# Cross-attention followed by a two-choice mixture-of-experts feed-forward layer

A Trainium2 kernel in raw Bass, and a series of changes to it. Each change is traced through the code, then its result is given.

The attention stage runs 16 batches of 256 tokens: SyncE loads inputs, VectorE and GpSimd make the layer-norm statistics and split queries and keys into a high part and a rest, and TensorE stacks those parts through 0/1 pick matrices into `scores` before computing attention scores. Rows for each token's two chosen experts are scattered into the DRAM buffer `disp`. The expert stage takes each expert's region as one `first` tile of 128 rows and then as many `rest` tiles of 256 rows as the count in `tiles` asks for, with three rotating weight stages. TensorE forms gate, up and down products, ScalarE and VectorE evacuate them, and GpSimd adds the weighted rows to `out` by indirect DMA. Semaphores with running counts, held in registers where the tile count is known only at run time, order all engines.

## The inputs

The reference program's inputs, by name, type and shape:

~~~text
x: float32 [16, 256, 256]
ctx_1024: float32 [16, 256, 256]
g_xattn: float32 [1]
g_ffn: float32 [1]
L0_xattn_w_q: float32 [256, 256]
L0_xattn_b_q: float32 [256]
L0_xattn_w_k: float32 [256, 256]
L0_xattn_b_k: float32 [256]
L0_xattn_w_v: float32 [256, 256]
L0_xattn_b_v: float32 [256]
L0_xattn_w_o: float32 [256, 256]
L0_xattn_b_o: float32 [256]
L0_ffn_conf_w: float32 [8, 256]
L0_ffn_conf_b: float32 [8]
L0_ffn_gate_w: float32 [8, 1024, 256]
L0_ffn_up_w: float32 [8, 1024, 256]
L0_ffn_down_w: float32 [8, 256, 1024]
L0_ffn_wealth: float32 [8]
~~~

## The kernel

This version passes the check below. Parts that the changes do not touch are left out, as marked.

~~~python
import concourse.bass as bass
from concourse import mybir
from contextlib import ExitStack
BATCHES, SEQ, D = 16, 256, 256
HEADS, DK = 16, 16
EXPERTS, INNER = 8, 1024
P = 128
TOKENS = BATCHES * SEQ
HC = D // P
QT = SEQ // P
SLOT = 32
GROUPS = HEADS * SLOT // P
HPG = P // SLOT
STACK = 64
HPP = P // STACK
HPAIRS = HEADS // HPP
SHIFT = 3 * DK
TILE = 256
TT = TILE // P
FIRST = P
REGION = TOKENS + TILE
STAGES = 3
ROW = 272
COMB = D
TOKCOL = D + EXPERTS
NFIRST, NCONST = 6, 13
BLOCKS = P // DK // HPP
MISC = 3
IC = INNER // P
PAIRS = IC // 2
WCOLS = 3 * HC * INNER
EPS = 1e-5
FAR = -3.0e38
# ... lines 34 to 36 left out
ALU = mybir.AluOpType
ACT = mybir.ActivationFunctionType
AX = mybir.AxisListType
def build_program(nc, x, ctxT, wq, wk, wv, wo, bq, bk, bv, bo, confT, conf_b, wealth, g_attn, g_ffn,
                  gate_T, up_T, down_T, ident, tri, expert_row, expert_no, token_no, ones_at, pick_rows, pad_rows, out):
    disp = nc.dram_tensor("dispatched", [EXPERTS * REGION, ROW], fp32, kind="Internal").ap()
    with ExitStack() as keep:
        def sb(stack, name, shape, dt=fp32):
            return stack.enter_context(nc.sbuf_tensor(name, shape, dt))
        def sem(name):
            return keep.enter_context(nc.semaphore(name))
# ... lines 48 to 57 left out
        def load_third(eng, e, n, to):
            of = (gate_T, up_T, down_T)[n][e]
            eng.dma_start(to[:, n * third:(n + 1) * third], of).then_inc(s_stage[e % STAGES][n], 16)
# ... lines 61 to 65 left out
    def __init__(self, eng, name, seen):
        self.eng, self.seen, self.register = eng, seen, eng.alloc_register(name)
    def wait_ge(self, semaphore, value):
        if not isinstance(value, int):
            self.eng.reg_mov(self.register, value)
            value = self.register
        self.eng.wait_ge(*self.seen)
        self.eng.wait_ge(semaphore, value)
def attention_stage(nc, sb_in, sem, load_third, stage, disp, out, x, ctxT, wq, wk, wv, wo,
                    bq, bk, bv, bo, confT, conf_b, wealth, g_attn, g_ffn, ident, tri,
                    expert_row, expert_no, token_no, ones_at, pick_rows, pad_rows, idn, pads, s_padded, counts, tiles):
    with ExitStack() as own:
        def sb(name, shape, dt=fp32):
            return sb_in(own, name, shape, dt)
# ... lines 80 to 107 left out
        rstd2 = sb("rstd2", [P, QT])
        shift2 = sb("shift2", [P, QT])
        xn = sb("xn", [P, QT, D])
        xT = sb("xT", [P, HC, SEQ])
        dense = {what: sb(f"{what}_dense", [P, HC, SEQ]) for what in "QK"}
        high = {what: sb(f"{what}_high", [P, HC, SEQ], f32r) for what in "QK"}
        rest = {what: sb(f"{what}_rest", [P, HC, SEQ], f32r) for what in "QK"}
        q = [sb(f"queries{i}", [P, HPAIRS, SEQ], f32r) for i in range(2)]
        k = [sb(f"keys{i}", [P, HPAIRS, SEQ], f32r) for i in range(2)]
        picks = {what: sb(f"picks_{what}", [P, QT, P], f32r) for what in ("Q high", "Q rest", "K high", "K rest")}
        ones_row = sb("ones_row", [P, 1])
        max_neg = sb("max_neg", [P, QT, HEADS])
        max_rows = sb("max_rows", [HEADS, SEQ], f32r)
        v = [sb(f"values{i}", [P, QT, HEADS, SLOT]) for i in range(2)]
        probs = [sb(f"probs{i}", [P, HPG, QT, SEQ]) for i in range(2)]
        oS = sb("oS", [P, GROUPS, SEQ])
        rsum = sb("rsum", [P, QT, HEADS])
        on = sb("on", [P, QT, D])
        oT = sb("oT", [P, HC, SEQ])
# ... lines 127 to 150 left out
        scores = own.enter_context(nc.psum_tensor("scores", [P, HPP * QT, SEQ], fp32))
        maxps = own.enter_context(nc.psum_tensor("maxps", [P, 2, QT, SEQ], fp32))
        pv = own.enter_context(nc.psum_tensor("pv", [P, 512], fp32))
        misc = own.enter_context(nc.psum_tensor("misc", [P, MISC, 2, 256], fp32))
# ... lines 155 to 162 left out
        AHEAD, NEXT, LATE = ["K", "TX", "Q"], ["V", "MT"], ["RK"]
        BACK = ["TO0", "TO1", "TN", "WO", "TX2", "LG"]
        FULL = ["V", "TO0", "TO1", "K", "TX", "TN", "WO", "RK", "Q", "TX2", "MT", "LG"]
        class Use:
            def __init__(self, order, before, rounds=None):
                self.order, self.before = order, before
                self.phase, self.rounds = (before % MISC, before // MISC) if rounds is None else (0, rounds)
# ... lines 170 to 172 left out
            def bank(self, what):
                return misc[:, self.place(what)[0]]
            def freed(self, what):
                return misc_read[self.place(what)[0]]
# ... lines 177 to 180 left out
            def written(self, eng, what):
                eng.wait_ge(s["misc_written"], self.before + (self.order.index(what) + 1))
            def read(self, eng, what):
                n, uses = self.place(what)
                eng.wait_ge(misc_read[n], uses + 1)
        UNITS = ["S0", "S1", "S2", "S3", "S4", "K0", "S5", "S6", "S7", "K1", "Q0", "Q1"]
        STACKS = ["K0", "K1", "Q0", "Q1"]
# ... lines 188 to 193 left out
        def first_stack_unit(b, what):
            return b * len(STACKS) + STACKS.index(what)
        def after_all(use):
            return use.before + len(use.order)
        PRO0 = Use(["TX", "K", "Q"], 0)
        PRO1 = Use(["V", "TX", "K", "Q", "MT"], after_all(PRO0))
        def without(*parts):
            return [n for n in FULL if not any(n in part for part in parts)]
# ... lines 202 to 210 left out
        EPILOGUE = Use(without(AHEAD, NEXT), after_all(ITER15))
        EPILOGUE2 = Use(LATE + ["COUNT"], after_all(EPILOGUE))
        def over_batches(eng, body):
            body(0, 0, ITER0, True, True, False, False)
            body(1, 1, ITER1, True, True, True, False)
# ... lines 216 to 220 left out
        def of_batch(b, t):
            return x_all[:, bass.ds(b, 1), t, :].rearrange("p o d -> p (o d)")
        def is_first(b):
            return isinstance(b, int) and b == 0
# ... lines 225 to 233 left out
        def pad_experts(eng, experts):
            eng.wait_ge(s["pads_loaded"], 16)
            eng.wait_ge(s["counted"], 1)
            for e in experts:
                n = eng.value_load(counts[0:1, e:e + 1], min_val=0, max_val=TOKENS)
                eng.dma_start(disp[bass.ds(n + e * REGION, TILE)].rearrange("(t p) d -> p t d", p=P),
                              pads[:].unsqueeze(1).to_broadcast([P, TT, ROW])).then_inc(s_padded[min(e, 1)], 16)
        block = own.enter_context(nc.Block())
        @block.sync
        def _(sp):
            def load_x(b, loaded="x_loaded"):
                sp.dma_start(x_all[:, b], x[b].rearrange("(t p) d -> p t d", p=P)).then_inc(s[loaded], 16)
            def load(of_all, name):
                for to, of in of_all:
                    sp.dma_start(to, of).then_inc(s[name], 16)
            def load_ctx(b, par):
                if not is_first(b):
                    sp.wait_ge(s["ctx_loaded"], b * 16)
                sp.dma_start(cT[par][:], ctxT[bass.ds(b, 1)].rearrange("o (c p) s -> p (o c) s", p=P)).then_inc(s["ctx_loaded"], 16)
            load_x(0)
            first = ((idn[:], ident), (wk_s[:], wk.rearrange("(c p) n -> p c n", p=P)), (bk_s[:], bk),
                     (wq_s[:], wq.rearrange("(c p) n -> p c n", p=P)), (bq_s[:], bq), (ones_row[:], ones_at))
            assert len(first) == NFIRST
            load(first[:1], "first_loaded")
            load_ctx(0, 0)
            load(first[1:], "first_loaded")
            load(((probs[0][:, :, 0, :], pick_rows),), "picks_loaded")
            load_ctx(1, 1)
            sp.wait_ge(s["x_loaded"], 16)
            load_x(1)
            consts = ((wv_s[:], wv.rearrange("(c p) n -> p c n", p=P)), (bv_s[:], bv),
                      (gates[:, 0:1], g_attn), (gates[:, 1:2], g_ffn), (bo_s[:], bo),
                      (wo_s[:], wo.rearrange("(c p) n -> p c n", p=P)),
                      (conf_s[:], confT.rearrange("(c p) n -> p c n", p=P)), (cb_s[:], conf_b),
                      (wealth_s[:], wealth), (eoff[:], expert_row), (eno[:], expert_no),
                      (tri_s[:], tri), (tok[:], token_no))
            assert len(consts) == NCONST
            load(consts, "consts_loaded")
            load(((pads[:], pad_rows),), "pads_loaded")
            def store_shift(b, par, use):
                use.read(sp, "MT")
                for u in range(HPP):
                    row_ = u * STACK + SHIFT
                    sp.dma_start(q[par][row_:row_ + 1].bitcast(fp32), max_rows[u * HPAIRS:(u + 1) * HPAIRS].bitcast(fp32)).then_inc(s["shifted"], 16)
            for b in range(2, BATCHES):
                load_x(b, "x_rest_loaded")
            store_shift(0, 0, PRO1)
            sp.wait_ge(s["pads_loaded"], 16)
            sp.dma_start(out[TOKENS:], pads[:, 0:D]).then_inc(s["pads_stored"], 16)
            def store_residual(b, use):
                use.read(sp, "WO")
                sp.dma_start(out[bass.ds(b * SEQ, SEQ)].rearrange("(t p) d -> p t d", p=P),
                             x_all[:, bass.ds(b, 1)].rearrange("p o t d -> p (o t) d")).then_inc(s["x2_stored"], 16)
            def body(b, par, use, ahead, nxt, back, late):
                if ahead:
                    sp.wait_ge(s["misc_written"], use.before)
                    load_ctx(b + 2, par)
                if back:
                    store_residual(b - 1, use)
                if nxt:
                    store_shift(b + 1, 1 - par, use)
            over_batches(sp, body)
            store_residual(BATCHES - 1, EPILOGUE)
            pad_experts(sp, range(0, EXPERTS, 2))
            sp.wait_ge(s["x2_stored"], 16 * BATCHES)
            sp.wait_ge(s["pads_stored"], 16)
        @block.tensor
        def _(pe):
            mm = nc.tensor.matmul
            def turn(source, what, use):
                use.free(pe, what)
                for t in range(QT):
# ... lines 306 to 308 left out
            def turn_x(b, use):
                pe.wait_ge(s["ln_done"], b * QT + QT)
                turn(xn, "TX", use)
            def project(weights, source, what, use):
                use.free(pe, what)
                for o in range(HC):
# ... lines 315 to 320 left out
            def project_k(b, par, use):
                pe.wait_ge(s["ctx_loaded"], b * 16 + 16)
                project(wk_s, cT[par], "K", use)
            def project_v(par, use):
# ... lines 325 to 327 left out
                        last = mm(use.bank("V")[:, t, :], cT[par][:, c, t * P:(t + 1) * P], wv_s[:, c, :], start=c == 0, stop=c == HC - 1)
                last.then_inc(s["misc_written"], 1)
            def write_unit(n):
                if not (isinstance(n, int) and n == 0):
                    pe.wait_ge(s["unit_read"], n)
            def stack(b, what, c, n):
                if c == 0:
                    pe.wait_ge(s["q_split" if what == "Q" else "k_split"], b + 1)
                write_unit(n)
                for i in range(QT):
                    for part, source in (("high", high), ("rest", rest)):
                        for half in range(HPP):
                            r = slice(half * STACK, (half + 1) * STACK)
                            last = mm(scores[:, half * QT + i, :], picks[f"{what} {part}"][r, i, :], source[what][r, c, :],
                                      start=part == "high", stop=part == "rest")
                last.then_inc(s["unit_written"], 1)
            def max_scores(b, par, pair, units):
                if pair == 0:
                    pe.wait_ge(s["unit_read"], units)
                if not (is_first(b) and pair == 0):
                    pe.wait_ge(s["max_taken"], b * HPAIRS + pair)
                for t in range(QT):
                    for u in range(HPP):
                        r = slice(u * STACK, u * STACK + SHIFT)
                        last = mm(maxps[:, u, t, :], q[par][r, pair, t * P:(t + 1) * P], k[par][r, pair, :], start=True, stop=True)
                last.then_inc(s["max_scored"], 1)
# ... lines 354 to 359 left out
            def score(b, par, pair):
                if pair == 0:
                    pe.wait_ge(s["shifted"], b * (16 * HPP) + 16 * HPP)
                write_unit(unit(b, f"S{pair}"))
                for t in range(QT):
# ... lines 365 to 405 left out
            def ranks(b, use):
# ... lines 407 to 413 left out
                last.then_inc(s["misc_written"], 1)
            pe.wait_ge(s["first_loaded"], 16 * NFIRST)
            turn_x(0, PRO0)
            project_k(0, 0, PRO0)
# ... lines 418 to 435 left out
            turn_maxima(0, PRO1)
            def body(b, par, use, ahead, nxt, back, late):
                def max_of_next(pair):
                    if nxt:
# ... lines 440 to 574 left out
            def body(b, par, use, ahead, nxt, back, late):
                def stack_ahead(what):
                    if ahead:
                        read_stack(par, what[0], int(what[1]), unit(b, what))
                if ahead:
                    norm_x(b + 2)
                exps(b, 0)
                exps(b, 1)
                if ahead:
                    read_k(b + 2, use)
                    read_whole(xT[:], "TX", use)
                exps(b, 2)
                if back:
                    read_whole(oT[:], "TN", use)
                read_pv(b, 0)
                exps(b, 3)
                exps(b, 4)
                if late:
                    second_weight(b - 2)
                stack_ahead("K0")
                read_pv(b, 1)
                exps(b, 5)
                if ahead:
                    read_q(b + 2, use)
                exps(b, 6)
                if back:
                    norm_x2(b - 1, 1 - par)
                read_pv(b, 2)
                exps(b, 7)
                if back:
                    read_whole(x2T[:], "TX2", use)
                stack_ahead("K1")
                read_pv(b, 3)
                stack_ahead("Q0")
                if back:
                    sigmoid(use)
                stack_ahead("Q1")
# ... lines 612 to 620 left out
        def _(dve):
            V = nc.vector
# ... lines 623 to 626 left out
            def stats_x(b):
                if isinstance(b, int) and b < 2:
                    dve.wait_ge(s["x_loaded"], b * 16 + 16)
                else:
                    dve.wait_ge(s["x_rest_loaded"], 16 * (BATCHES - 2))
                if not is_first(b):
                    alone.wait_ge(s["ln_stats"], b)
                link = chain(alone, "ln_chain", QT, b)
                for t in range(QT):
                    link(V.bn_stats(stats[:, t, :], of_batch(b, t)))
                if not is_first(b):
                    alone.wait_ge(s["ln_done"], b * QT)
                for t in range(QT):
                    last = V.bn_aggr(mv[:, t, :], stats[:, t, :])
                last.then_inc(s["ln_stats"], 1)
            def norm_heads(b, t, use):
                use.written(dve, f"TO{t}")
                heads = use.bank(f"TO{t}")[:].rearrange("p a (h c) -> p (a h) c", c=SLOT)
                V.reciprocal(rsum[:, t, :], heads[:, :, DK]).then_inc(s["sums_inverted"], 1)
                dve.wait_ge(s["sums_inverted"], b * QT + (t + 1))
                V.tensor_tensor(on[:, t, :].rearrange("p (h d) -> p h d", d=DK), heads[:, :, 0:DK],
                                rsum[:, t, :].unsqueeze(2).to_broadcast([P, HEADS, DK]), ALU.mult).then_inc(use.freed(f"TO{t}"), 1)
            def residual(b, use):
                use.written(dve, "WO")
# ... lines 651 to 669 left out
            def maxima(b, pair):
                dve.wait_ge(s["max_scored"], b * HPAIRS + (pair + 1))
                to = max_neg[:].rearrange("p t (u n) -> p u t n", u=HPP)[:, :, :, pair]
                V.tensor_reduce(to, maxps[:], AX.X, ALU.max, negate=True).then_inc(s["max_taken"], 1)
            def read_maxima(b, use):
                use.written(dve, "MT")
                if not is_first(b):
                    dve.wait_ge(s["shifted"], b * (16 * HPP))
                V.tensor_copy(max_rows[:], use.bank("MT")[0:HEADS, 0, :]).then_inc(use.freed("MT"), 1)
            def read_logits(b, use):
# ... lines 680 to 724 left out
                link(V.tensor_tensor(c8[:], m2[:], spread(w2), ALU.mult))
                dve.wait_ge(s["rows_chain"], b * 14 + 14)
                V.tensor_tensor(row[par][:, :, COMB:COMB + EXPERTS], t8[:], c8[:], ALU.add).then_inc(s["rows_ready"], 1)
            def rest_part(b, what):
                dve.wait_ge(s["high_chain"], b * 2 + (1 if what == "K" else 2))
                V.tensor_tensor(rest[what][:], dense[what][:], high[what][:].bitcast(fp32),
                                ALU.subtract).then_inc(s["q_split" if what == "Q" else "k_split"], 1)
            stats_x(0)
            dve.wait_ge(s["picks_loaded"], 16)
            for n, what in enumerate("QK"):
                for m, part in enumerate(("high", "rest")):
                    last = V.tensor_copy(picks[f"{what} {part}"][:], probs[0][:, 2 * n + m, 0, :].rearrange("p (i c) -> p i c", i=QT))
            last.then_inc(s["picks_ready"], 1)
            stats_x(1)
            V.memset(v[0][:], 1.0)
            V.memset(v[1][:], 1.0)
            V.memset(macc[:].bitcast(fp32), 0.0)
            rest_part(0, "K")
            for rows in row:
                V.memset(rows[:, :, D:], 0.0)
            rest_part(0, "Q")
# ... lines 746 to 757 left out
            read_maxima(0, PRO1)
            def body(b, par, use, ahead, nxt, back, late):
                def max_of_next(pair):
                    if nxt:
                        maxima(b + 1, pair)
                if ahead:
                    stats_x(b + 2)
                if nxt:
                    read_v(1 - par, use)
                max_of_next(0)
                if back:
                    norm_heads(b - 1, 0, use)
                max_of_next(1)
                if back:
                    norm_heads(b - 1, 1, use)
                max_of_next(2)
                if late:
                    first_choice(b - 2)
                max_of_next(3)
                if late:
                    second_choice(b - 2)
                if back:
                    residual(b - 1, use)
                max_of_next(4)
                if late:
                    positions(b - 2, par, use)
                max_of_next(5)
                max_of_next(6)
                max_of_next(7)
                if nxt:
                    read_maxima(b + 1, use)
                if back:
                    read_logits(b - 1, use)
# ... lines 791 to 805 left out
            link(V.tensor_scalar(tiles[:], EPILOGUE2.bank("COUNT")[:, 0, 0:EXPERTS], float(TILE - 1 - FIRST), None, ALU.add))
            V.tensor_single_scalar(tiles[:], tiles[:], TILE.bit_length() - 1, ALU.arith_shift_right).then_inc(s["counted"], 1)
            dve.wait_ge(s["counted"], 1)
        @block.gpsimd
        def _(pool):
            G = nc.gpsimd
            alone = Alone(pool, "pool_awaited", (s["half_made"], 1))
            def scale_of(b, name, stats_ready, mv_, rstd_, shift_, done):
                alone.wait_ge(s[stats_ready], b + 1)
                link = chain(alone, name, 3, b)
                link(G.tensor_scalar(rstd_[:], mv_[:, :, 1], EPS, None, ALU.add))
                link(G.tensor_tensor(rstd_[:], rstd_[:], minus_half[:], ALU.pow))
                link(G.tensor_tensor(shift_[:], mv_[:, :, 0], rstd_[:], ALU.mult))
                G.tensor_scalar(shift_[:], shift_[:], -1.0, None, ALU.mult).then_inc(s[done], 1)
            def scale_x(b):
                scale_of(b, "scale_chain", "ln_stats", mv, rstd, shift, "ln_scaled")
            def add_bias(b):
                pool.wait_ge(s["ln_done"], b * QT + QT)
                xb = x_all[:, bass.ds(b, 1)].rearrange("p o t d -> p (o t) d")
                G.tensor_tensor(xb, xb, bo_s[:].unsqueeze(1).to_broadcast([P, QT, D]), ALU.add).then_inc(s["bias_added"], 1)
            def split(b, what, use, units):
                use.read(alone, what)
                if not is_first(b):
                    alone.wait_ge(s["unit_written"], units)
                G.tensor_copy(high[what][:], dense[what][:]).then_inc(s["high_chain"], 1)
                alone.wait_ge(s["high_chain"], b * 2 + (1 if what == "K" else 2))
                G.tensor_tensor(rest[what][:], dense[what][:], high[what][:].bitcast(fp32),
                                ALU.subtract).then_inc(s["q_split" if what == "Q" else "k_split"], 1)
            def scatter(b, par):
                alone.wait_ge(s["rows_ready"], b + 1)
                for t in range(QT):
                    for c in range(2):
                        pool.indirect_dma_start(disp, bass.IndirectOffsetOnAxis(posi[:, c, t:t + 1], axis=0),
                                                row[par][:, t, :], None).then_inc(s["scattered"], 16)
            G.memset(minus_half[:], -0.5).then_inc(s["half_made"], 1)
            pool.wait_ge(s["half_made"], 1)
            scale_x(0)
            scale_x(1)
            pool.wait_ge(s["first_loaded"], 16 * NFIRST)
            pool.wait_ge(s["ctx_loaded"], 32)
            for n in range(3):
                load_third(pool, 0, n, stage)
            pool.wait_ge(s["consts_loaded"], 16 * NCONST)
            pool.wait_ge(s["consts_made"], 2)
            G.tensor_scalar(bo_s[:], bo_s[:], tg[:, 0:1], None, ALU.mult).then_inc(s["values_made"], 1)
            pool.wait_ge(s["values_made"], 1)
            add_bias(0)
            add_bias(1)
            def body(b, par, use, ahead, nxt, back, late):
                if ahead:
                    scale_x(b + 2)
                    split(b + 2, "K", use, units_before(b) + (UNITS.index("K1") + 1 - len(UNITS)))
                if back:
                    scale_of(b - 1, "scale2_chain", "ln2_stats", mv2, rstd2, shift2, "ln2_scaled")
                if ahead:
                    split(b + 2, "Q", use, units_before(b))
                if late:
                    scatter(b - 2, par)
                if ahead:
                    add_bias(b + 2)
# ... lines 866 to 868 left out
            scatter(BATCHES - 1, (BATCHES - 1) % 2)
            pool.wait_ge(s["scattered"], BATCHES * 16 * 2 * QT)
def expert_stage(nc, sb_in, sem, load_third, disp, out, idn, tiles, stage, s_stage, s_hi, s_split, s_padded):
    with ExitStack() as own:
        def sb(name, shape, dt=fp32):
            return sb_in(own, name, shape, dt)
# ... lines 875 to 892 left out
        turned = own.enter_context(nc.psum_tensor("turned", [P, HC, TILE], fp32))
        gate = [own.enter_context(nc.psum_tensor(f"gate{i}", [P, 2, TILE], fp32)) for i in range(2)]
        up = [own.enter_context(nc.psum_tensor(f"up{i}", [P, 2, TILE], fp32)) for i in range(2)]
        down = [own.enter_context(nc.psum_tensor(f"down{i}", [P, 512], fp32)) for i in range(TT)]
        flip = own.enter_context(nc.psum_tensor("flip", [P, IC // 2, FIRST], fp32))
# ... lines 898 to 915 left out
        HALVES = [(0, 0), (1, 0), (0, 1), (1, 1), (2, 0), (2, 1)]
        def part(n, half):
            start = n * third + half * (third // 2)
            return slice(start, start + third // 2)
        def weights(of, mat):
            return of[:, mat * third:(mat + 1) * third].rearrange("p (c n) -> p c n", c=IC if mat == 2 else HC)
        def wait_stage(eng, e, n):
            eng.wait_ge(s_stage[e % STAGES][n], 16 * (e // STAGES + 1))
        def over_tiles(eng, name, first, rest, before_rest=None):
            r = eng.alloc_register(name)
            eng.reg_mov(r, 0)
            for e in range(EXPERTS):
                before = None if e == 0 else eng.snap(r)
                first(e, before, 0 if e == 0 else before + e)
                count = eng.value_load(tiles[0:1, e:e + 1], min_val=0, max_val=TOKENS // TILE)
                with eng.If(count > 0):
                    if before_rest:
                        before_rest(e)
                    with eng.Fori(0, count) as j:
                        done = eng.snap(r)
                        rest(e, j, done, done + (e + 1))
                        eng.reg_add(r, r, 1)
            return eng.snap(r)
        def over_tiles_hinted(eng, name, first, rest, before_rest):
            r = eng.alloc_register(name)
            has_rest = eng.alloc_register(name + "_has_rest")
            eng.reg_mov(r, 0)
            for e in range(EXPERTS):
                before = None if e == 0 else eng.snap(r)
                count = eng.value_load(tiles[0:1, e:e + 1], min_val=0, max_val=TOKENS // TILE)
                eng.reg_alu(has_rest, count, 1, op=ALU.min)
                to_branch = eng.mark_branch_hint_location(hint=has_rest)
                first(e, before, 0 if e == 0 else before + e)
                body, end = f"{name}_rest_{e}", f"{name}_end_{e}"
                eng.br_lt(count, 1, on_true=end, on_false=body).branch_hint(to_branch)
                with nc.body(body, valid_engines=[eng.engine]):
                    before_rest(e)
                    with eng.Fori(0, count) as j:
                        done = eng.snap(r)
                        rest(e, j, done, done + (e + 1))
                        eng.reg_add(r, r, 1)
                nc.switch_bb(end)
            return eng.snap(r)
        def is_zero(n):
            return isinstance(n, int) and n == 0
        block = own.enter_context(nc.Block())
        @block.sync
        def _(sp):
            def load_rows(first_row):
                sp.dma_start(xg[:], disp[bass.ds(first_row, TILE)].rearrange("(t p) d -> p t d", p=P)).then_inc(s_rows, 16)
            def first(e, r, n):
                if not is_zero(n):
                    sp.wait_ge(s_noted, n)
                if e < 2:
                    sp.wait_ge(s_padded[e], 16 if e == 0 else 16 * (EXPERTS - 1))
                load_rows(e * REGION)
            def rest(e, j, r, n):
                sp.wait_ge(s_noted, n)
                load_rows(j * TILE + (e * REGION + FIRST))
            done = over_tiles(sp, "sp_count", first, rest)
            sp.wait_ge(s_noted, done + EXPERTS)
            load_rows(0)
        @block.tensor
        def _(pe):
            mm = nc.tensor.matmul
            def turn_rows(after_load):
                pe.wait_ge(s_rows, after_load)
                for t in range(TT):
                    for c in range(HC):
                        last = nc.tensor.transpose(turned[:, c, t * P:(t + 1) * P], xg[:, t, c * P:(c + 1) * P], idn[:])
                last.then_inc(s_turned, 1)
# ... lines 987 to 996 left out
            def contract(pair, r_before, n):
# ... lines 998 to 1005 left out
                if pair == PAIRS - 1:
                    last.then_inc(s_down, 1)
            def rest(e, j, r, n):
                pe.wait_ge(s_xlo, n + 1)
                gate_up(0, n)
                gate_up(1, n)
                gate_up(2, n)
                contract(0, r, n)
                gate_up(3, n)
                contract(1, r, n)
                turn_rows(n * 16 + 32)
                contract(2, r, n)
                contract(3, r, n)
            def before_rest(e):
                for n in range(3):
                    pe.wait_ge(s_split[n], 2 * (e + 1))
# ... lines 1022 to 1039 left out
            def first_contract(e, half, pieces):
                pe.wait_ge(s_flipped, 2 * e + half + 1)
                w = weights(stages[e % STAGES], 2)
                for i in pieces:
                    at = half * (IC // 2) + i
                    last = mm(down[0][:, 0:D], hT[half][:, i, :], w[:, at, :], start=at == 0, stop=at == IC - 1)
                return last
            def first(e, r, n):
                pe.wait_ge(s_xlo, n + 1)
                first_gate_up(e, 0, n)
                first_gate_up(e, 1, n)
                flip_h(e, 0, n)
                turn_rows(n * 16 + 32)
                wait_stage(pe, e, 2)
                if not is_zero(n):
                    pe.wait_ge(s_y, n * TT)
                first_contract(e, 0, (0, 1))
                flip_h(e, 1, n)
                first_contract(e, 0, (2, 3))
                first_contract(e, 1, range(IC // 2)).then_inc(s_down, 1)
            turn_rows(16)
            over_tiles_hinted(pe, "pe_count", first, rest, before_rest)
        @block.scalar
        def _(act):
            def high_of_rows(done):
                act.wait_ge(s_turned, done)
                nc.scalar.activation(x_full[:], turned[:, :, 0:FIRST], ACT.Copy)
                nc.scalar.activation(x_hi[:], turned[:], ACT.Copy).then_inc(s_xhi, 1)
            def rest(e, j, r, n):
                for pair in range(PAIRS):
                    act.wait_ge(s_pair, n * PAIRS + (pair + 1))
                    nc.scalar.activation(silu[pair % 2][:], gate[pair % 2][:], ACT.Silu).then_inc(s_silu, 1)
                    act.wait_ge(s_made, n * PAIRS + (pair + 3))
                    nc.scalar.activation(h_hi[:, 2 * pair:2 * pair + 2, :], h[pair % 2][:], ACT.Copy).then_inc(s_hhi, 1)
                high_of_rows(n + 2)
            def first(e, r, n):
                def round_weights(*halves):
                    for m, half in halves:
                        wait_stage(act, e, m)
                        nc.scalar.activation(hi[:, part(m, half)], stages[e % STAGES][:, part(m, half)], ACT.Copy).then_inc(s_hi, 1)
                def first_silu(half):
                    act.wait_ge(s_pair, n * PAIRS + (2 * half + 2))
                    nc.scalar.activation(silu[half][:], gate[half][:], ACT.Silu).then_inc(s_silu, 2)
                def read_flip(half):
                    act.wait_ge(s_flip, 2 * e + half + 1)
                    nc.scalar.activation(hT[half][:], flip[:], ACT.Copy).then_inc(s_flipped, 1)
                round_weights(*HALVES[:3])
                first_silu(0)
                if not is_zero(n):
                    act.wait_ge(s_down, n)
                round_weights(*HALVES[3:5])
                first_silu(1)
                read_flip(0)
                round_weights(*HALVES[5:])
                read_flip(1)
                high_of_rows(n + 2)
            high_of_rows(1)
            over_tiles(act, "act_count", first, rest)
        @block.vector
        def _(dve):
            V = nc.vector
            def rest_of_rows(done):
                dve.wait_ge(s_xhi, done)
                V.tensor_tensor(x_lo[:], turned[:], x_hi[:].bitcast(fp32), ALU.subtract).then_inc(s_xlo, 1)
            def note_rows(e):
                V.tensor_copy(noted_token[:], xg[:, :, TOKCOL].bitcast(i32))
                V.tensor_copy(noted_weight[:], xg[:, :, COMB + e]).then_inc(s_noted, 1)
            def next_rows(r, n, firsts):
                dve.wait_ge(s_noted, n + 1)
                if firsts > 0:
                    dve.wait_ge(s_added, r * (16 * TT) + 16)
                if firsts > 1:
                    dve.wait_ge(s_first_added, 16 * (firsts - 1))
                V.tensor_copy(token[:], noted_token[:])
                V.tensor_copy(weight[:], noted_weight[:]).then_inc(s_moved, 1)
                rest_of_rows(n + 2)
                dve.wait_ge(s_moved, n + 1)
                dve.wait_ge(s_down, n + 1)
            def rest(e, j, r, n):
                note_rows(e)
                dve.wait_ge(s_flipped, 2 * e + 2)
                for pair in range(PAIRS):
                    dve.wait_ge(s_silu, n * PAIRS + (pair + 1))
                    V.tensor_tensor(h[pair % 2][:], silu[pair % 2][:], up[pair % 2][:], ALU.mult).then_inc(s_made, 1)
                    dve.wait_ge(s_hhi, r * PAIRS + (pair + 1))
                    V.tensor_tensor(h_lo[:, 2 * pair:2 * pair + 2, :], h[pair % 2][:],
                                    h_hi[:, 2 * pair:2 * pair + 2, :].bitcast(fp32), ALU.subtract).then_inc(s_hlo, 1)
                next_rows(r, n, e + 1)
                for t in range(TT):
                    V.tensor_scalar(y[:, t, :], down[t][:, 0:D], weight[:, t:t + 1], None, ALU.mult).then_inc(s_y, 1)
            def first(e, r, n):
                def rest_of_weights(*halves):
                    for m, half in halves:
                        dve.wait_ge(s_hi, len(HALVES) * e + HALVES.index((m, half)) + 1)
                        V.tensor_tensor(lo[:, part(m, half)], stages[e % STAGES][:, part(m, half)],
                                        hi[:, part(m, half)].bitcast(fp32), ALU.subtract).then_inc(s_split[m], 1)
                def first_h(half):
                    if e > 0:
                        dve.wait_ge(s_flipped, 2 * e)
                    dve.wait_ge(s_silu, n * PAIRS + (2 * half + 2))
                    V.tensor_tensor(h[half][:], silu[half][:], up[half][:], ALU.mult).then_inc(s_made, 2)
                note_rows(e)
                rest_of_weights(*HALVES[:2])
                first_h(0)
                rest_of_weights(*HALVES[2:4])
                first_h(1)
                rest_of_weights(*HALVES[4:])
                next_rows(r, n, e)
                V.tensor_scalar(y[:, 0, :], down[0][:, 0:D], weight[:, 0:1], None, ALU.mult).then_inc(s_y, TT)
            V.memset(note[:], 0.0).then_inc(s_made, 2)
            rest_of_rows(1)
            over_tiles(dve, "dve_count", first, rest)
        @block.gpsimd
        def _(pool):
            alone = Alone(pool, "pool_awaited2", (s_stage[0][0], 16))
            def wait_added(firsts, r, t=0):
                alone.wait_ge(s_added, r * (16 * TT) + 16 * (t + 1))
                if firsts > 1:
                    pool.wait_ge(s_first_added, 16 * (firsts - 1))
            def load_weights(e):
                for n in range(3):
                    load_third(pool, e, n, stages[e % STAGES])
            for e in range(1, STAGES):
                load_weights(e)
            def first(e, r, n):
                if 0 < e and e + STAGES - 1 < EXPERTS:
                    alone.wait_ge(s_down, n)
                    for m in range(3):
                        pool.wait_ge(s_split[m], 2 * e)
                    load_weights(e + STAGES - 1)
                pool.wait_ge(s_y, n * TT + TT)
                if e > 0:
                    wait_added(e, r)
                pool.indirect_dma_start(out, bass.IndirectOffsetOnAxis(token[:, 0:1], axis=0),
                                        y[:, 0, :], None, compute_op=ALU.add).then_inc(s_added if e == 0 else s_first_added, 16)
            def rest(e, j, r, n):
                for t in range(TT):
                    pool.wait_ge(s_y, n * TT + (t + 1))
                    wait_added(e + 1, r, t)
                    pool.indirect_dma_start(out, bass.IndirectOffsetOnAxis(token[:, t:t + 1], axis=0),
                                            y[:, t, :], None, compute_op=ALU.add).then_inc(s_added, 16)
            done = over_tiles(pool, "pool_count", first, rest)
            wait_added(EXPERTS, done)
def kernel(x, ctx_1024, g_xattn, g_ffn, L0_xattn_w_q, L0_xattn_b_q, L0_xattn_w_k, L0_xattn_b_k,
           L0_xattn_w_v, L0_xattn_b_v, L0_xattn_w_o, L0_xattn_b_o, L0_ffn_conf_w, L0_ffn_conf_b,
           L0_ffn_gate_w, L0_ffn_up_w, L0_ffn_down_w, L0_ffn_wealth):
    import numpy as np
    import concourse.bacc as bacc
    from concourse.bass_utils import run_bass_kernel_spmd
    def a(value):
        return np.asarray(value)
    blocks = P // DK
    heads = [blocks * c + i for c in range(HC) for i in range(blocks)]
    def head_columns(w):
        return np.ascontiguousarray(w.reshape(HEADS, DK, D)[heads].reshape(D, D).T)
    def head_rows(b):
        return np.ascontiguousarray(b.reshape(HEADS, DK)[heads].reshape(HC, P).T)
    def on_partitions(row, repeat=1):
        return np.ascontiguousarray(np.broadcast_to(np.tile(row.reshape(-1), repeat), (P, row.size * repeat)))
    def by_partition(w):
        e, rows, cols = w.shape
        return np.ascontiguousarray(w.transpose(0, 2, 1).reshape(e, cols // P, P, rows).transpose(0, 2, 1, 3).reshape(e, P, -1))
    pad_rows = np.zeros((P, ROW), np.float32)
    pad_rows[:, TOKCOL] = np.arange(TOKENS, TOKENS + P, dtype=np.int32).view(np.float32)
    pick_rows = np.zeros((P, 2, 2, QT, P), np.float32)
    for n, terms in enumerate((((0, 2), (1,)), ((0, 1), (2,)))):
        for part in range(2):
            for i in range(BLOCKS):
                for u in range(HPP):
                    for term in terms[part]:
                        for dim in range(DK):
                            pick_rows[DK * (HPP * i + u) + dim, n, part, i % QT, STACK * u + DK * term + dim] = 1
    ones_at = np.zeros((P, 1), np.float32)
    ones_at[SHIFT::STACK] = 1
    experts = np.arange(EXPERTS, dtype=np.float32)
    arrays = {
        "x": a(x),
        "ctxT": np.ascontiguousarray(a(ctx_1024).transpose(0, 2, 1)),
        "wq": head_columns(a(L0_xattn_w_q)),
        "wk": head_columns(a(L0_xattn_w_k)),
        "wv": np.ascontiguousarray(a(L0_xattn_w_v).T),
# ... lines 1221 to 1230 left out
        "gate_T": by_partition(a(L0_ffn_gate_w)),
        "up_T": by_partition(a(L0_ffn_up_w)),
        "down_T": by_partition(a(L0_ffn_down_w)),
        "ident": np.eye(P, dtype=np.float32),
        "tri": np.triu(np.ones((P, P), np.float32), 1),
        "expert_row": on_partitions(experts * REGION, QT),
        "expert_no": on_partitions(experts, QT),
        "token_no": np.ascontiguousarray(np.arange(TOKENS, dtype=np.int32).reshape(-1, P).T),
        "ones_at": ones_at,
        "pick_rows": pick_rows.reshape(P, HPG, SEQ),
        "pad_rows": pad_rows,
    }
    nc = bacc.Bacc("TRN2", target_bir_lowering=False, num_devices=1)
    handles = {name: nc.dram_tensor(name, list(v.shape), mybir.dt.from_np(v.dtype), kind="ExternalInput").ap()
               for name, v in arrays.items()}
    out = nc.dram_tensor("out", [TOKENS + P, D], fp32, kind="ExternalOutput").ap()
    build_program(nc, out=out, **handles)
    result = run_bass_kernel_spmd(nc, [arrays], core_ids=[0])
    return result.results[0]["out"][:TOKENS].reshape(BATCHES, SEQ, D)
~~~

## The check

Each version is built for the chip and then run in the instruction-level simulator with its race detector on. The run must end, and the outputs must be finite and agree with the reference within bounds. A version can fail by a data race (a PSUM bank conflict among them), a semaphore race, a deadlock, NaN or inf, wrong values, a read of memory that it has not written, or a refusal by the build. The simulator fills memory that was never written with NaN and refuses most reads of bytes that still belong to an earlier tile.

## Change 1, to the kernel above

~~~diff
--- before.py
+++ after.py
@@ -114,7 +114,7 @@
         rest = {what: sb(f"{what}_rest", [P, HC, SEQ], f32r) for what in "QK"}
         q = [sb(f"queries{i}", [P, HPAIRS, SEQ], f32r) for i in range(2)]
         k = [sb(f"keys{i}", [P, HPAIRS, SEQ], f32r) for i in range(2)]
-        picks = {what: sb(f"picks_{what}", [P, QT, P], f32r) for what in ("Q high", "Q rest", "K high", "K rest")}
+        picks = {what: sb(f"picks_{what}", [P, BLOCKS, P], f32r) for what in ("Q high", "Q rest", "K high", "K rest")}
         ones_row = sb("ones_row", [P, 1])
         max_neg = sb("max_neg", [P, QT, HEADS])
         max_rows = sb("max_rows", [HEADS, SEQ], f32r)
@@ -257,7 +257,7 @@
             load(first[:1], "first_loaded")
             load_ctx(0, 0)
             load(first[1:], "first_loaded")
-            load(((probs[0][:, :, 0, :], pick_rows),), "picks_loaded")
+            load(((probs[0][:], pick_rows),), "picks_loaded")
             load_ctx(1, 1)
             sp.wait_ge(s["x_loaded"], 16)
             load_x(1)
@@ -334,12 +334,9 @@
                 if c == 0:
                     pe.wait_ge(s["q_split" if what == "Q" else "k_split"], b + 1)
                 write_unit(n)
-                for i in range(QT):
-                    for part, source in (("high", high), ("rest", rest)):
-                        for half in range(HPP):
-                            r = slice(half * STACK, (half + 1) * STACK)
-                            last = mm(scores[:, half * QT + i, :], picks[f"{what} {part}"][r, i, :], source[what][r, c, :],
-                                      start=part == "high", stop=part == "rest")
+                for i in range(BLOCKS):
+                    mm(scores[:, i, :], picks[what + " high"][:, i, :], high[what][:, c, :], start=True, stop=False)
+                    last = mm(scores[:, i, :], picks[what + " rest"][:, i, :], rest[what][:, c, :], start=False, stop=True)
                 last.then_inc(s["unit_written"], 1)
             def max_scores(b, par, pair, units):
                 if pair == 0:
@@ -731,9 +728,10 @@
                                 ALU.subtract).then_inc(s["q_split" if what == "Q" else "k_split"], 1)
             stats_x(0)
             dve.wait_ge(s["picks_loaded"], 16)
+            loaded = probs[0][:].rearrange("p m t (h c) -> p m (t h) c", c=P)
             for n, what in enumerate("QK"):
                 for m, part in enumerate(("high", "rest")):
-                    last = V.tensor_copy(picks[f"{what} {part}"][:], probs[0][:, 2 * n + m, 0, :].rearrange("p (i c) -> p i c", i=QT))
+                    last = V.tensor_copy(picks[f"{what} {part}"][:], loaded[:, 2 * n + m])
             last.then_inc(s["picks_ready"], 1)
             stats_x(1)
             V.memset(v[0][:], 1.0)
@@ -1058,7 +1056,7 @@
                 first_contract(e, 0, (2, 3))
                 first_contract(e, 1, range(IC // 2)).then_inc(s_down, 1)
             turn_rows(16)
-            over_tiles_hinted(pe, "pe_count", first, rest, before_rest)
+            over_tiles(pe, "pe_count", first, rest, before_rest)
         @block.scalar
         def _(act):
             def high_of_rows(done):
@@ -1189,7 +1187,7 @@
     def a(value):
         return np.asarray(value)
     blocks = P // DK
-    heads = [blocks * c + i for c in range(HC) for i in range(blocks)]
+    heads = [HPP * (blocks // HPP * c + i % (blocks // HPP)) + i // (blocks // HPP) for c in range(HC) for i in range(blocks)]
     def head_columns(w):
         return np.ascontiguousarray(w.reshape(HEADS, DK, D)[heads].reshape(D, D).T)
     def head_rows(b):
@@ -1201,14 +1199,14 @@
         return np.ascontiguousarray(w.transpose(0, 2, 1).reshape(e, cols // P, P, rows).transpose(0, 2, 1, 3).reshape(e, P, -1))
     pad_rows = np.zeros((P, ROW), np.float32)
     pad_rows[:, TOKCOL] = np.arange(TOKENS, TOKENS + P, dtype=np.int32).view(np.float32)
-    pick_rows = np.zeros((P, 2, 2, QT, P), np.float32)
+    pick_rows = np.zeros((P, 2, 2, BLOCKS, P), np.float32)
     for n, terms in enumerate((((0, 2), (1,)), ((0, 1), (2,)))):
         for part in range(2):
             for i in range(BLOCKS):
                 for u in range(HPP):
                     for term in terms[part]:
                         for dim in range(DK):
-                            pick_rows[DK * (HPP * i + u) + dim, n, part, i % QT, STACK * u + DK * term + dim] = 1
+                            pick_rows[DK * (BLOCKS * u + i) + dim, n, part, i, STACK * u + DK * term + dim] = 1
     ones_at = np.zeros((P, 1), np.float32)
     ones_at[SHIFT::STACK] = 1
     experts = np.arange(EXPERTS, dtype=np.float32)
@@ -1237,7 +1235,7 @@
         "expert_no": on_partitions(experts, QT),
         "token_no": np.ascontiguousarray(np.arange(TOKENS, dtype=np.int32).reshape(-1, P).T),
         "ones_at": ones_at,
-        "pick_rows": pick_rows.reshape(P, HPG, SEQ),
+        "pick_rows": pick_rows.reshape(P, HPG, QT, SEQ),
         "pad_rows": pad_rows,
     }
     nc = bacc.Bacc("TRN2", target_bir_lowering=False, num_devices=1)
~~~

The change gives each of the BLOCKS pick matrices its own full-height slice, so `stack` contracts all 128 partitions, reorders `heads` and `pick_rows`, and moves the PE loop to `over_tiles`. Two things are to be checked: whether `heads` and `pick_rows` put the same head in each `scores` block as before, and whether all of `probs[0]` stays untouched from the `pick_rows` load until `picks_ready`.

In the kernel as printed `heads` is 0 to 15 in order, so block i of chunk c carries head 8c + 2i + u in half u. The new list gives row block 4u + i the head `HPP * (4c + i) + u`, and the new `pick_rows` line sends rows `DK * (BLOCKS * u + i) + dim` to columns `STACK * u + DK * term + dim` of slice i. Each block keeps its heads, and the other rows of the slice are zero. Every matmul in `stack` spans all 128 rows, and each block ends its pair before the next `start=True` in its bank.

The load fills 4 × 2 × 256 = 2,048 columns of `probs[0]`, and `(t h)` equals i. Up to `picks_ready` the printed Vector lines only read it. Probabilities need `score`, which waits for `shifted` at 32; `store_shift(0, 0, PRO1)` follows `read_maxima(0, PRO1)`, queued behind the copies. The slices stay intact.

`over_tiles` hands TensorE `before + e` and `done + (e + 1)`, and runs `before_rest(e)` ahead of the loop, so its counts agree with the other engines' `over_tiles`.

Verdict: it passes the check.

Result: the version passed the check.

## Change 2, on top of change 1

~~~diff
--- before.py
+++ after.py
@@ -838,11 +838,9 @@
             G.memset(minus_half[:], -0.5).then_inc(s["half_made"], 1)
             pool.wait_ge(s["half_made"], 1)
             scale_x(0)
-            scale_x(1)
-            pool.wait_ge(s["first_loaded"], 16 * NFIRST)
-            pool.wait_ge(s["ctx_loaded"], 32)
             for n in range(3):
                 load_third(pool, 0, n, stage)
+            scale_x(1)
             pool.wait_ge(s["consts_loaded"], 16 * NCONST)
             pool.wait_ge(s["consts_made"], 2)
             G.tensor_scalar(bo_s[:], bo_s[:], tg[:, 0:1], None, ALU.mult).then_inc(s["values_made"], 1)
@@ -1056,7 +1054,7 @@
                 first_contract(e, 0, (2, 3))
                 first_contract(e, 1, range(IC // 2)).then_inc(s_down, 1)
             turn_rows(16)
-            over_tiles(pe, "pe_count", first, rest, before_rest)
+            over_tiles_hinted(pe, "pe_count", first, rest, before_rest)
         @block.scalar
         def _(act):
             def high_of_rows(done):
~~~

The change issues the three `load_third` DMAs for expert 0 before `scale_x(1)`, drops the Pool waits on `first_loaded` and `ctx_loaded`, and returns the PE loop to `over_tiles_hinted`. Two things are to be checked: whether no later Pool instruction relies on the dropped waits, and whether `over_tiles_hinted` gives `first` and `rest` the same counts and waits as `over_tiles`.

`first_loaded` counts the loads of `idn`, `wk_s`, `bk_s`, `wq_s`, `bq_s` and `ones_row`; `ctx_loaded` counts loads into `cT`. The printed Pool lines that follow read none of these. `scale_x` reads `mv` after `ln_stats`; `bo_s` and `tg` come after `consts_loaded` at 208 and `consts_made` at 2; `add_bias` waits for `ln_done`, `split` for its read of the bank, `scatter` for `rows_ready`. `load_third` copies a kernel input into `stage`, which no other printed attention line touches. The dropped waits guarded no operand.

Both helpers set r to 0, add 1 per `rest`, and pass `before + e` to `first` and `done + (e + 1)` to `rest`. `br_lt(count, 1, on_true=end, on_false=body)` skips exactly when `If(count > 0)` would, and `before_rest(e)` heads the body. `has_rest` feeds only the hint. The earlier read of `tiles` is ordered too: `turn_rows(16)` waits for `s_rows`, whose load waited for `s_padded[0]`, whose DMA waited for `counted`, raised by the write of `tiles`. TensorE's counts match the other engines'.

Verdict: it passes the check.

Result: the version passed the check.

## Change 3, on top of change 1

~~~diff
--- before.py
+++ after.py
@@ -838,11 +838,9 @@
             G.memset(minus_half[:], -0.5).then_inc(s["half_made"], 1)
             pool.wait_ge(s["half_made"], 1)
             scale_x(0)
-            scale_x(1)
-            pool.wait_ge(s["first_loaded"], 16 * NFIRST)
-            pool.wait_ge(s["ctx_loaded"], 32)
             for n in range(3):
                 load_third(pool, 0, n, stage)
+            scale_x(1)
             pool.wait_ge(s["consts_loaded"], 16 * NCONST)
             pool.wait_ge(s["consts_made"], 2)
             G.tensor_scalar(bo_s[:], bo_s[:], tg[:, 0:1], None, ALU.mult).then_inc(s["values_made"], 1)
@@ -933,26 +931,6 @@
                         done = eng.snap(r)
                         rest(e, j, done, done + (e + 1))
                         eng.reg_add(r, r, 1)
-            return eng.snap(r)
-        def over_tiles_hinted(eng, name, first, rest, before_rest):
-            r = eng.alloc_register(name)
-            has_rest = eng.alloc_register(name + "_has_rest")
-            eng.reg_mov(r, 0)
-            for e in range(EXPERTS):
-                before = None if e == 0 else eng.snap(r)
-                count = eng.value_load(tiles[0:1, e:e + 1], min_val=0, max_val=TOKENS // TILE)
-                eng.reg_alu(has_rest, count, 1, op=ALU.min)
-                to_branch = eng.mark_branch_hint_location(hint=has_rest)
-                first(e, before, 0 if e == 0 else before + e)
-                body, end = f"{name}_rest_{e}", f"{name}_end_{e}"
-                eng.br_lt(count, 1, on_true=end, on_false=body).branch_hint(to_branch)
-                with nc.body(body, valid_engines=[eng.engine]):
-                    before_rest(e)
-                    with eng.Fori(0, count) as j:
-                        done = eng.snap(r)
-                        rest(e, j, done, done + (e + 1))
-                        eng.reg_add(r, r, 1)
-                nc.switch_bb(end)
             return eng.snap(r)
         def is_zero(n):
             return isinstance(n, int) and n == 0
@@ -1161,7 +1139,7 @@
                 load_weights(e)
             def first(e, r, n):
                 if 0 < e and e + STAGES - 1 < EXPERTS:
-                    alone.wait_ge(s_down, n)
+                    pool.wait_ge(s_down, n)
                     for m in range(3):
                         pool.wait_ge(s_split[m], 2 * e)
                     load_weights(e + STAGES - 1)
~~~

The change issues the `load_third` DMAs before `scale_x(1)` without the `first_loaded` and `ctx_loaded` waits, deletes the unused `over_tiles_hinted`, and makes the Pool wait on `s_down` directly. Two things are to be checked: whether the plain `s_down` wait still covers every read of the stage that `load_weights` refills, and whether `stage` is free when its first loads start.

For e from 1 to 5, `load_weights(e + STAGES - 1)` writes `stages[(e - 1) % 3]`, the stage of expert e - 1. `s_down` rises once per tile, and n is `before + e`: every tile of experts 0 to e - 1. The Trainium skill ("TensorE: Matmul & The Clock Gate") states that matmuls start and end in program order, so `s_down` at n closes all matmuls of those tiles. `s_split[m]` at 2e is two halves from each of e experts, and each VectorE half first awaited `s_hi`, which ScalarE raises after reading the same half. All readers are covered. `alone` had added only `s_stage[0][0]` at 16, a landing that expert 0's halves already awaited through `wait_stage`.

`load_third(pool, 0, n, stage)` now follows `scale_x(0)`. In the printed attention stage `stage` occurs only as an argument and in this call, and its source is a kernel input. Its readers begin with `wait_stage` at 16. No printed Pool line reads `cT` or the six arrays that `first_loaded` counts, so the dropped waits guarded no operand either. The stage is free, and the deleted helper had no caller in the version it starts from.

Verdict: it passes the check.

Result: the version passed the check.

## Change 4, to the kernel above

~~~diff
--- before.py
+++ after.py
@@ -1189,7 +1189,7 @@
     def a(value):
         return np.asarray(value)
     blocks = P // DK
-    heads = [blocks * c + i for c in range(HC) for i in range(blocks)]
+    heads = [HPP * (blocks // HPP * c + i % (blocks // HPP)) + i // (blocks // HPP) for c in range(HC) for i in range(blocks)]
     def head_columns(w):
         return np.ascontiguousarray(w.reshape(HEADS, DK, D)[heads].reshape(D, D).T)
     def head_rows(b):
~~~

The change reorders the `heads` list, which permutes the rows of the query and key weights and biases on the host, and leaves the rest as printed. Two things are to be checked: whether `pick_rows` and `stack` place the reordered heads in the pair and half that the later code expects, and whether each head's scores still meet that head's columns of `wv`.

In the kernel as printed `heads` is 0 to 15 in order. `pick_rows` sends rows `DK * (HPP * i + u) + dim` to half u of block i, so pair 4c + i holds heads 8c + 2i and 8c + 2i + 1. The new list makes the eight row blocks of chunk 0 hold heads 0, 2, 4, 6, 1, 3, 5, 7. `pick_rows` and `stack` still take neighbouring row blocks, so the pairs become (0, 2), (4, 6), (1, 3), (5, 7) where (0, 1), (2, 3), (4, 5), (6, 7) belong. Chunk 1 is shuffled alike.

Queries and keys pass through the same list, so each score is a proper score of some head. The values do not: `"wv"` is `np.ascontiguousarray(a(L0_xattn_w_v).T)`, in natural order. The place of head 1 therefore weights head 1's values with head 2's probabilities. Only heads 0, 7, 8 and 15 keep their places; the other twelve are mismatched. No buffer or wait is altered, so the run ends with finite outputs, but the attention result is wrong and everything after it inherits the error.

Verdict: it gives wrong values.

Result: the version gave wrong values.

~~~text
output 0 (16, 256, 256): relative error 1.016e-01 (under 2e-2 is asked for); farthest at (8, 98, 45): 0.9964813590049744 for -0.5202333927154541
~~~

## Change 5, on top of change 3

~~~diff
--- before.py
+++ after.py
@@ -838,9 +838,11 @@
             G.memset(minus_half[:], -0.5).then_inc(s["half_made"], 1)
             pool.wait_ge(s["half_made"], 1)
             scale_x(0)
+            scale_x(1)
+            pool.wait_ge(s["first_loaded"], 16 * NFIRST)
+            pool.wait_ge(s["ctx_loaded"], 32)
             for n in range(3):
                 load_third(pool, 0, n, stage)
-            scale_x(1)
             pool.wait_ge(s["consts_loaded"], 16 * NCONST)
             pool.wait_ge(s["consts_made"], 2)
             G.tensor_scalar(bo_s[:], bo_s[:], tg[:, 0:1], None, ALU.mult).then_inc(s["values_made"], 1)
@@ -1139,7 +1141,7 @@
                 load_weights(e)
             def first(e, r, n):
                 if 0 < e and e + STAGES - 1 < EXPERTS:
-                    pool.wait_ge(s_down, n)
+                    alone.wait_ge(s_down, n)
                     for m in range(3):
                         pool.wait_ge(s_split[m], 2 * e)
                     load_weights(e + STAGES - 1)
~~~

The change puts `scale_x(1)` and the waits on `first_loaded` and `ctx_loaded` back in front of the `load_third` DMAs, and routes the Pool's `s_down` wait through `alone`. Two things are to be checked: whether those waits can all be met by work that does not itself await the Pool, and whether the `alone` wait on `s_down` precedes every refill of a stage still being read.

`scale_x(1)` waits for `ln_stats` at 2. VectorE's `stats_x(1)` needs `x_loaded` at 32, its own first `ln_stats`, and `ln_done` at 2, the normalised rows of batch 0, whose scale and shift `scale_x(0)` makes; that call stands earlier in the Pool stream. `picks_loaded`, awaited before it on VectorE, is a SyncE load. `first_loaded` needs 16 × 6 = 96 from SyncE's six loads, and `ctx_loaded` reaches 32 through `load_ctx(0, 0)` and `load_ctx(1, 1)`, the second waiting only for the first. SyncE's waits up to there are on its own loads. None of these waits needs Pool work placed after the three loads, so no circle forms.

Refills happen for e from 1 to 5 and put experts 3 to 7 into stages 0, 1, 2, 0, 1, each last used by expert e - 1. `alone.wait_ge(s_down, n)` stands first in that branch; n equals the tiles of experts 0 to e - 1, each counted once by its closing down matmul. `s_split[m]` at 2e then closes VectorE's halves and, through `s_hi`, ScalarE's. The seen pair, `s_stage[0][0]` at 16, was needed already by `round_weights` of expert 0.

Verdict: it passes the check.

Result: the version passed the check.

## Change 6, on top of change 2

~~~diff
--- before.py
+++ after.py
@@ -838,9 +838,11 @@
             G.memset(minus_half[:], -0.5).then_inc(s["half_made"], 1)
             pool.wait_ge(s["half_made"], 1)
             scale_x(0)
+            scale_x(1)
+            pool.wait_ge(s["first_loaded"], 16 * NFIRST)
+            pool.wait_ge(s["ctx_loaded"], 32)
             for n in range(3):
                 load_third(pool, 0, n, stage)
-            scale_x(1)
             pool.wait_ge(s["consts_loaded"], 16 * NCONST)
             pool.wait_ge(s["consts_made"], 2)
             G.tensor_scalar(bo_s[:], bo_s[:], tg[:, 0:1], None, ALU.mult).then_inc(s["values_made"], 1)
~~~

The change moves `scale_x(1)` and the waits on `first_loaded` and `ctx_loaded` back in front of the three `load_third` DMAs for expert 0. Two things are to be checked: whether `ln_stats`, `first_loaded` and `ctx_loaded` reach their thresholds without needing Pool work placed after them, and whether the later loads still raise `s_stage` for every engine that awaits expert 0's weights.

`ln_stats` must reach 2 for `scale_x(1)`. The first increment is `stats_x(0)`, which needs `x_loaded` at 16. The second is `stats_x(1)`, which needs `load_x(1)` and `ln_done` at 2; batch 0's normalisation takes its scale from `scale_x(0)`, already issued by Pool. `first_loaded` reaches 96 with six SyncE loads, and `ctx_loaded` reaches 32 with two, `load_ctx(1, 1)` waiting for 16 from the one before. SyncE awaits no Pool result on the way there. All three thresholds come from work that depends on no later Pool line.

Each `load_third(pool, 0, n, stage)` adds 16 to `s_stage[0][n]` on landing, whatever its place in the stream. ScalarE's `wait_stage(act, 0, m)` and TensorE's `wait_stage(pe, e, 2)` ask for 16 × (0 // 3 + 1) = 16, and the expert stage's `alone` on Pool asks for `s_stage[0][0]` at 16. The three loads precede the Pool body over the batches and all of the expert stage, and no printed attention line waits on `s_stage`. Each waiter gets its 16, so the later issue blocks nobody.

Verdict: it passes the check.

Result: the version passed the check.

## Change 7, to the kernel above

~~~diff
--- before.py
+++ after.py
@@ -114,7 +114,8 @@
         rest = {what: sb(f"{what}_rest", [P, HC, SEQ], f32r) for what in "QK"}
         q = [sb(f"queries{i}", [P, HPAIRS, SEQ], f32r) for i in range(2)]
         k = [sb(f"keys{i}", [P, HPAIRS, SEQ], f32r) for i in range(2)]
-        picks = {what: sb(f"picks_{what}", [P, QT, P], f32r) for what in ("Q high", "Q rest", "K high", "K rest")}
+        picks = {what: sb(f"picks_{what}", [P, P], f32r) for what in ("Q high", "Q rest", "K high", "K rest")}
+        picks_in = sb("picks_in", [P, 4, P])
         ones_row = sb("ones_row", [P, 1])
         max_neg = sb("max_neg", [P, QT, HEADS])
         max_rows = sb("max_rows", [HEADS, SEQ], f32r)
@@ -257,7 +258,7 @@
             load(first[:1], "first_loaded")
             load_ctx(0, 0)
             load(first[1:], "first_loaded")
-            load(((probs[0][:, :, 0, :], pick_rows),), "picks_loaded")
+            load(((picks_in[:], pick_rows),), "picks_loaded")
             load_ctx(1, 1)
             sp.wait_ge(s["x_loaded"], 16)
             load_x(1)
@@ -334,11 +335,11 @@
                 if c == 0:
                     pe.wait_ge(s["q_split" if what == "Q" else "k_split"], b + 1)
                 write_unit(n)
-                for i in range(QT):
+                for i in (0, 1):
                     for part, source in (("high", high), ("rest", rest)):
-                        for half in range(HPP):
-                            r = slice(half * STACK, (half + 1) * STACK)
-                            last = mm(scores[:, half * QT + i, :], picks[f"{what} {part}"][r, i, :], source[what][r, c, :],
+                        for block in (i, i + HPP):
+                            r = slice(block * HPP * DK, (block + 1) * HPP * DK)
+                            last = mm(scores[:, block, :], picks[f"{what} {part}"][r, :], source[what][r, c, :],
                                       start=part == "high", stop=part == "rest")
                 last.then_inc(s["unit_written"], 1)
             def max_scores(b, par, pair, units):
@@ -733,7 +734,7 @@
             dve.wait_ge(s["picks_loaded"], 16)
             for n, what in enumerate("QK"):
                 for m, part in enumerate(("high", "rest")):
-                    last = V.tensor_copy(picks[f"{what} {part}"][:], probs[0][:, 2 * n + m, 0, :].rearrange("p (i c) -> p i c", i=QT))
+                    last = V.tensor_copy(picks[f"{what} {part}"][:], picks_in[:, 2 * n + m])
             last.then_inc(s["picks_ready"], 1)
             stats_x(1)
             V.memset(v[0][:], 1.0)
@@ -1201,14 +1202,14 @@
         return np.ascontiguousarray(w.transpose(0, 2, 1).reshape(e, cols // P, P, rows).transpose(0, 2, 1, 3).reshape(e, P, -1))
     pad_rows = np.zeros((P, ROW), np.float32)
     pad_rows[:, TOKCOL] = np.arange(TOKENS, TOKENS + P, dtype=np.int32).view(np.float32)
-    pick_rows = np.zeros((P, 2, 2, QT, P), np.float32)
+    pick_rows = np.zeros((P, 2, 2, P), np.float32)
     for n, terms in enumerate((((0, 2), (1,)), ((0, 1), (2,)))):
         for part in range(2):
             for i in range(BLOCKS):
                 for u in range(HPP):
                     for term in terms[part]:
                         for dim in range(DK):
-                            pick_rows[DK * (HPP * i + u) + dim, n, part, i % QT, STACK * u + DK * term + dim] = 1
+                            pick_rows[DK * (HPP * i + u) + dim, n, part, STACK * u + DK * term + dim] = 1
     ones_at = np.zeros((P, 1), np.float32)
     ones_at[SHIFT::STACK] = 1
     experts = np.arange(EXPERTS, dtype=np.float32)
@@ -1237,7 +1238,7 @@
         "expert_no": on_partitions(experts, QT),
         "token_no": np.ascontiguousarray(np.arange(TOKENS, dtype=np.int32).reshape(-1, P).T),
         "ones_at": ones_at,
-        "pick_rows": pick_rows.reshape(P, HPG, SEQ),
+        "pick_rows": pick_rows.reshape(P, 4, P),
         "pad_rows": pad_rows,
     }
     nc = bacc.Bacc("TRN2", target_bir_lowering=False, num_devices=1)
~~~

The change keeps one pick matrix per kind, loads it through a new buffer `picks_in`, and has `stack` contract 32 partitions per block. Two things are to be checked: whether matmuls from different 32-row groups never write one bank of `scores` at the same time, and whether every 32-row slice of `picks` and its start partition are legal and select that block's heads.

`scores` has four blocks of 256 fp32 columns, 1 KiB each, so blocks 0 and 1 share one 2 KiB bank and blocks 2 and 3 the next. With `for block in (i, i + HPP)` the order for i = 0 is high 0, high 2, rest 0, rest 2; then i = 1 begins with high 1. Block 0 contracts rows 0 to 31 and block 1 rows 32 to 63. Both write all 128 partitions of the same bank, and no wait stands between rest 0 and high 1: `unit_read` is awaited only before the whole unit.

The Trainium skill ("PSUM — Partial Sum Buffer") states that different row tiles may not write one bank and quadrant at the same time and that software must order them. The kernel as printed used rows 0 to 63 for the first bank only and 64 to 127 for the second.

The slices themselves are legal: they start at 0, 32, 64 and 96, and rows 32i to 32i + 31 hold heads 8c + 2i and 8c + 2i + 1, as `pick_rows` expects. The collision on `scores` comes in the first `stack` call, at block 1's opening matmul.

Verdict: it fails with a data race.

Result: the version failed with a data race.

~~~text
PsumBankConflict: PSUM bank conflict (core 0): PE WRITE(scores) and the earlier PE WRITE(scores) both use PSUM bank 0, partitions 0-31, and nothing orders them: the earlier instruction is PE instruction #15 and engine PE is only synchronized with PE instructions through #8. PSUM collision: two Tensor Engine matmuls from different row tiles (stationary operands at SBUF partitions 0 and 32, tiling mode 32x128) write the same PSUM bank quadrant (partitions 0-127 and 0-127) without ordering. The PE array runs different row tiles of one tiling mode concurrently; on trn2 this is NRT error 1004 (PSUM_COLLISION) at 4 or more fp32 columns per matmul and silently wrong sums at 1-2 columns. Order the two with a semaphore wait, or put them on different banks. (neuron-cc's scheduler fences such pairs, in a pass concourse does not run; Tile serializes the accesses to each PSUM bank.)
[cut]
~~~
